# A change to a kernel

A Trainium2 kernel in Tile for eight cores. Each change is traced through the code before it is run; then its result is given, and at the end why.

## The inputs

From the reference program:

~~~python
kernel_name = 'mk_perceiver_d1_seqx_r8_bc90d6'
~~~

The reference program's inputs, by name, type and shape, before any split over the cores:

~~~text
x: bfloat16 [1, 128, 256]
ctx_1024: bfloat16 [1, 2048, 128]
L0_xattn_Wq: bfloat16 [256, 2048]
L0_xattn_Wk: bfloat16 [128, 2048]
L0_xattn_Wv: bfloat16 [128, 2048]
L0_xattn_Wo: bfloat16 [2048, 256]
L0_xattn_gq: bfloat16 [128]
L0_xattn_gk: bfloat16 [128]
L0_attn_gamma: bfloat16 [256]
L0_attn_beta: bfloat16 [256]
L0_attn_W_in: bfloat16 [1024, 256]
L0_attn_W_out: bfloat16 [256, 512]
L0_attn_dt: bfloat16 [512]
L0_ffn_router_w: bfloat16 [16, 256]
L0_ffn_expert_bias: bfloat16 [16]
L0_ffn_gate_proj: bfloat16 [16, 256, 224]
L0_ffn_up_proj: bfloat16 [16, 256, 224]
L0_ffn_down_proj: bfloat16 [16, 224, 256]
~~~

## The kernel

This version passes the check below.

~~~python
from concourse import bass, mybir
from concourse.masks import make_identity
AF = mybir.ActivationFunctionType
ALU = mybir.AluOpType
AX = mybir.AxisListType
BF = mybir.dt.bfloat16
F32 = mybir.dt.float32
CORES = ("core_a", "core_b", "hbm")
GROUPS = [list(range(8))]
EPS = 1e-5
GMAX = 5.0
SLOW_ENGINES = (mybir.EngineType.PE, mybir.EngineType.DVE, mybir.EngineType.Activation, mybir.EngineType.Pool)
def input_shard_spec():
    return {
        "L0_xattn_Wq": (None, CORES),
        "L0_xattn_Wk": (None, CORES),
        "L0_xattn_Wv": (None, CORES),
        "L0_xattn_Wo": (CORES, None),
        "L0_attn_W_in": (CORES, None),
        "L0_attn_W_out": (CORES, None),
        "L0_ffn_router_w": (CORES, None),
        "L0_ffn_expert_bias": (CORES,),
        "L0_ffn_gate_proj": (CORES, None, None),
        "L0_ffn_up_proj": (CORES, None, None),
        "L0_ffn_down_proj": (CORES, None, None),
    }
def kernel(tc, ins, outs):
    nc = tc.nc
    with tc.sbuf_pool(name="sb", bufs=1) as sb, tc.psum_pool(name="ps", bufs=1) as ps:
        with tc.manual_schedule(), nc.allow_non_contiguous_dma("short vectors, one element a partition"):
            body(tc, nc, ins, outs[0], sb, ps)
def body(tc, nc, ins, out, sb, ps):
    ins = {k: v[tuple(slice(None) for _ in v.shape)] for k, v in ins.items()}
    V, S, G, T = nc.vector, nc.scalar, nc.gpsimd, nc.tensor
    cnt = [0]
    BUFS = {"ks": 5, "ss": 1, "oT0": 1, "oT1": 1}
    def sbt(shape, dt, name):
        return sb.tile(shape, dt, name=name)
    def pst(shape, dt, tag):
        cnt[0] += 1
        return ps.tile(shape, dt, name=f"{tag}_{cnt[0]}", tag=tag, bufs=BUFS[tag])
    def flat(ap):
        return ap.rearrange("p a b -> p (a b)")
    S.preload_act_table_set("natural_log_exp_and_others")
    x_sb = sbt([128, 256], BF, "x_sb")
    ctx = [sbt([128, 4, 128], BF, f"ctx{g}") for g in range(4)]
    wq = sbt([128, 2, 256], BF, "wq")
    wk = sbt([128, 256], BF, "wk")
    wv = sbt([128, 256], BF, "wv")
    wo = sbt([128, 2, 256], BF, "wo")
    win = sbt([128, 256], BF, "win")
    wout = sbt([32, 512], BF, "wout")
    gp = sbt([128, 2, 2, 224], BF, "gp")
    up = sbt([128, 2, 2, 224], BF, "up")
    dp = sbt([112, 2, 2, 256], BF, "dp")
    rw = sbt([2, 256], BF, "rw")
    wt = sbt([128, 266], BF, "wt")
    gcol = sbt([128, 2], BF, "gcol")
    gam = sbt([128, 2], BF, "gam")
    bet = sbt([128, 2], BF, "bet")
    dtc = sbt([128, 4], BF, "dtc")
    ctx_v = ins["ctx_1024"][0].rearrange("(p n) c -> p n c", p=128)
    D = nc.sync.dma_start
    zer = sbt([128, 192], BF, "zer")
    V.memset(zer[:], 0.0)
    V.memset(wt[:, 256:266], 0.0)
    D(out=ctx[0][:], in_=ctx_v[:, 0:4, :])
    D(out=wk[:], in_=ins["L0_xattn_Wk"])
    D(out=ctx[1][:], in_=ctx_v[:, 4:8, :])
    D(out=x_sb[:], in_=ins["x"][0])
    D(out=wq[:], in_=ins["L0_xattn_Wq"].rearrange("(k p) n -> p k n", p=128))
    for g in range(2, 4):
        D(out=ctx[g][:], in_=ctx_v[:, 4 * g:4 * g + 4, :])
    D(out=wv[:], in_=ins["L0_xattn_Wv"])
    D(out=wo[:], in_=ins["L0_xattn_Wo"].rearrange("(h p) n -> p h n", p=128))
    D(out=dtc[:], in_=ins["L0_attn_dt"].rearrange("(c p) -> p c", p=128))
    D(out=win[:], in_=ins["L0_attn_W_in"])
    D(out=wout[:], in_=ins["L0_attn_W_out"])
    D(out=rw[:], in_=ins["L0_ffn_router_w"])
    D(out=wt[0:1, 260:262], in_=ins["L0_ffn_expert_bias"].unsqueeze(0))
    D(out=gam[:], in_=ins["L0_attn_gamma"].rearrange("(k p) -> p k", p=128))
    D(out=bet[:], in_=ins["L0_attn_beta"].rearrange("(k p) -> p k", p=128))
    for e in range(2):
        D(out=gp[:, e], in_=ins["L0_ffn_gate_proj"][e].rearrange("(k p) i -> p k i", p=128))
        D(out=up[:, e], in_=ins["L0_ffn_up_proj"][e].rearrange("(k p) i -> p k i", p=128))
        D(out=dp[:, e], in_=ins["L0_ffn_down_proj"][e].rearrange("(s p) d -> p s d", p=112))
    ident = sbt([128, 128], BF, "ident")
    make_identity(nc, ident[:])
    G.dma_start(out=gcol[:, 0:1], in_=ins["L0_xattn_gq"].unsqueeze(1))
    G.dma_start(out=gcol[:, 1:2], in_=ins["L0_xattn_gk"].unsqueeze(1))
    ss = pst([128, 512], F32, "ss")
    def warm(n, cols=190):
        for _ in range(n):
            T.matmul(ss[:, 320:320 + cols], lhsT=zer[:, 0:128], rhs=zer[:, 0:cols], start=True, stop=True, skip_group_check=True)
    warm(12, cols=192)
    eps_t = sbt([128, 1], F32, "eps_t")
    V.memset(eps_t[:], EPS)
    ek_t = sbt([128, 1], F32, "ek_t")
    V.memset(ek_t[:], 128.0 * EPS)
    eps2_t = sbt([128, 1], F32, "eps2_t")
    V.memset(eps2_t[:], EPS * EPS)
    one_bf = sbt([128, 128], BF, "one_bf")
    V.memset(one_bf[:], 1.0)
    w128 = sbt([128, 128], BF, "w128")
    V.memset(w128[:], 1.0 / 128.0)
    w256 = sbt([128, 128], BF, "w256")
    V.memset(w256[:], 1.0 / 256.0)
    sel = sbt([128, 16], BF, "sel")
    with nc.allow_low_precision("sums of one 1 and seven 0"):
        V.tensor_reduce(out=sel[:], in_=ident[:].rearrange("p (r t) -> p t r", t=16), axis=AX.X, op=ALU.add)
    def lnrs(out_ap, in_ap, name, scale=1.0, bias=None):
        tmp = sbt(list(out_ap.shape), F32, name)
        S.activation(tmp[:], in_ap, AF.Ln, scale=scale, **({} if bias is None else {"bias": bias}))
        S.activation(out_ap, tmp[:], AF.Exp, scale=-0.5)
    own = sbt([128, 8], BF, "own")
    with nc.allow_low_precision("sums of one 1 and zeros"):
        V.tensor_reduce(out=own[:], in_=ident[:].rearrange("p (r t) -> p r t", t=16), axis=AX.X, op=ALU.add)
    ctxT = [sbt([128, 4, 128], BF, f"ctxT{g}") for g in range(4)]
    sq = [sbt([128, 4, 128], BF, f"sq{u}") for u in range(8)]
    kb = [sbt([128, 512], BF, f"kb{u}") for u in range(8)]
    lk = sbt([128, 32], F32, "lk")
    rk = sbt([128, 32], F32, "rk")
    pT = sbt([128, 8, 512], BF, "pT")
    sc = sbt([128, 8, 512], F32, "sc")
    st = sbt([128, 6], F32, "st")
    mv = sbt([128, 2], F32, "mv")
    xc = sbt([128, 256], BF, "xc")
    wkT = sbt([128, 2, 128], BF, "wkT")
    xcT = sbt([128, 2, 128], BF, "xcT")
    tv = sbt([128, 1], F32, "tv")
    dg = sbt([128, 128], BF, "dg")
    gqk = sbt([128, 1], F32, "gqk")
    gqc = sbt([128, 1], F32, "gqc")
    psq = sbt([128, 2, 128], BF, "psq")
    pg = sbt([128, 2, 128], BF, "pg")
    rql = sbt([128, 2, 128], F32, "rql")
    rq = sbt([128, 2, 128], F32, "rq")
    qp = sbt([128, 2, 128], BF, "qp")
    x8 = sbt([128, 257], F32, "x8")
    rs = sbt([128, 2], F32, "rs")
    prs = sbt([128, 2], BF, "prs")
    nrs = sbt([128, 2], BF, "nrs")
    wvT = sbt([128, 2, 128], BF, "wvT")
    w2 = sbt([128, 2, 257], BF, "w2")
    rd = sbt([128, 2], F32, "rd")
    oTs = sbt([128, 2, 128], BF, "oTs")
    y0 = sbt([128, 257], F32, "y0")
    yb = sbt([128, 257], BF, "yb")
    wi_all = sbt([128, 8, 266], BF, "wi_all")
    wo_all = sbt([128, 4, 8, 32], BF, "wo_all")
    wts = sbt([128, 4, 32], BF, "wts")
    dminb = sbt([128, 1], BF, "dminb")
    dallb = sbt([1, 1], BF, "dallb")
    dmc = sbt([128, 1], F32, "dmc")
    edt = sbt([128, 4], F32, "edt")
    sdt = sbt([128, 1], F32, "sdt")
    sdtb = sbt([128, 1], BF, "sdtb")
    P = {}
    def op_bn(): V.bn_stats(st[:], x_sb[:])
    def op_agg(): V.bn_aggr(mv[:], st[:])
    def op_xc(): V.tensor_scalar(out=xc[:], in0=x_sb[:], scalar1=mv[:, 0:1], scalar2=None, op0=ALU.subtract)
    def pair_t(key, src):
        P[key] = pst([128, 2, 128], BF, "ks")
        for h in range(2):
            T.transpose(P[key][:, h, :], src[:, h * 128:(h + 1) * 128], ident[:])
    def op_xcT_t(): pair_t("xcT", xc)
    def op_xcT_e(): V.tensor_copy(out=xcT[:], in_=P["xcT"][:])
    def op_wkT_t(): pair_t("wkT", wk)
    def op_wkT_e(): V.tensor_copy(out=wkT[:], in_=P["wkT"][:])
    def op_pmm():
        P["p"] = pst([128, 2, 128], F32, "oT1")
        for h in range(2):
            for k in range(2):
                T.matmul(P["p"][:, h, :], lhsT=wq[:, k, h * 128:(h + 1) * 128], rhs=xcT[:, k, :], start=(k == 0), stop=(k == 1))
    def op_psq(): S.activation(psq[:], P["p"][:], AF.Square)
    def op_tv(): G.tensor_scalar(out=tv[:], in0=mv[:, 1:2], scalar1=EPS, scalar2=128.0 * EPS, op0=ALU.add, op1=ALU.mult)
    def op_dg(): G.tensor_scalar(out=dg[:], in0=ident[:], scalar1=tv[:], scalar2=None, op0=ALU.mult)
    def op_qs():
        P["qs"] = pst([128, 2, 128], F32, "oT0")
        T.matmul(P["qs"][:], lhsT=w128[:], rhs=psq[:], start=True, stop=False)
        T.matmul(P["qs"][:], lhsT=w128[:], rhs=dg[:].unsqueeze(1).to_broadcast([128, 2, 128]), start=False, stop=True)
    def op_rql(h): S.activation(rql[:, h], P["qs"][:, h], AF.Ln)
    def op_rqe(h): S.activation(rq[:, h], rql[:, h], AF.Exp, scale=-0.5)
    def op_gqk(): G.tensor_tensor(out=gqk[:], in0=gcol[:, 0:1], in1=gcol[:, 1:2], op=ALU.mult)
    def op_gcl(): G.tensor_scalar(out=gqc[:], in0=gqk[:], scalar1=GMAX, scalar2=-GMAX, op0=ALU.min, op1=ALU.max)
    def op_pg(): V.tensor_scalar(out=pg[:], in0=P["p"][:], scalar1=gqc[:], scalar2=None, op0=ALU.mult)
    def op_qr():
        P["qr"] = pst([128, 2, 128], F32, "oT1")
        for h in range(2):
            T.matmul(P["qr"][:, h, :], lhsT=wkT[:, h, :], rhs=pg[:, h, :], start=True, stop=True)
    def op_qp(h): V.tensor_tensor(out=qp[:, h], in0=P["qr"][:, h], in1=rq[:, h], op=ALU.mult)
    def op_tr(g):
        P["tr", g] = pst([128, 4, 128], BF, "ks")
        for n in range(4):
            T.transpose(P["tr", g][:, n, :], ctx[g][:, n, :], ident[:])
    def op_tre(g):
        if g in (1,):
            S.activation(ctxT[g][:], P["tr", g][:], AF.Copy)
        else:
            V.tensor_copy(out=ctxT[g][:], in_=P["tr", g][:])
    def op_k(u):
        h, g = divmod(u, 4)
        P["k", u] = pst([128, 512], F32, "ks")
        T.matmul(P["k", u][:], lhsT=wk[:, h * 128:(h + 1) * 128], rhs=flat(ctxT[g][:]), start=True, stop=True)
    def op_sq(u): S.activation(flat(sq[u][:]), P["k", u][:], AF.Square)
    def op_kc(u): V.tensor_copy(out=kb[u][:], in_=P["k", u][:])
    def op_kp(u): G.tensor_tensor(out=flat(sq[u][:]), in0=kb[u][:], in1=kb[u][:], op=ALU.mult)
    def op_ks(u):
        for n in range(4):
            T.matmul(ss[:, u * 4 + n:u * 4 + n + 1], lhsT=sq[u][:, n, :], rhs=one_bf[:, 0:1], start=True, stop=True, skip_group_check=True)
    def op_kl(a, b): S.activation(lk[:, 4 * a:4 * b], ss[:, 4 * a:4 * b], AF.Ln, bias=ek_t[:])
    def op_ke(a, b): S.activation(rk[:, 4 * a:4 * b], lk[:, 4 * a:4 * b], AF.Exp, scale=-0.5)
    def op_sc(u):
        h, g = divmod(u, 4)
        P["s", u] = pst([128, 4, 128], F32, "ks")
        for n in range(4):
            T.matmul(P["s", u][:, n, :], lhsT=ctxT[g][:, n, :], rhs=qp[:, h, :], start=True, stop=True)
    def op_ed(u):
        for n in range(4):
            S.activation(pT[:, u, n * 128:(n + 1) * 128], P["s", u][:, n, :], AF.Exp, scale=rk[:, 4 * u + n:4 * u + n + 1])
    def op_pm(u):
        V.tensor_tensor(
            out=sc[:, u, :].rearrange("p (n t) -> p n t", n=4), in0=P["s", u][:],
            in1=rk[:, 4 * u:4 * u + 4].unsqueeze(2).to_broadcast([128, 4, 128]), op=ALU.mult)
    def op_ex(a, b): S.activation(pT[:, a:b, :], sc[:, a:b, :], AF.Exp)
    def op_pv(u):
        h, g = divmod(u, 4)
        if g == 0:
            P["o", h] = pst([128, 512], F32, f"oT{h}")
        o = P["o", h]
        for n in range(4):
            first, last = g == 0 and n == 0, g == 3 and n == 3
            p = pT[:, u, n * 128:(n + 1) * 128]
            T.matmul(o[:, 0:128], lhsT=ctx[g][:, n, :], rhs=p, start=first, stop=last, skip_group_check=True)
            T.matmul(o[:, 128:129], lhsT=p, rhs=one_bf[:, 0:1], start=False, stop=last, skip_group_check=True)
    def op_wvT_t(): pair_t("wvT", wv)
    def op_wvT_e(): V.tensor_copy(out=wvT[:], in_=P["wvT"][:])
    def op_tree():
        prev, n = wo[:], 128
        while n:
            half = rs[:].unsqueeze(2) if n == 1 else sbt([128, 2, n], F32, f"wot{n}")[:]
            G.tensor_tensor(out=half, in0=prev[:, :, 0:n], in1=prev[:, :, n:2 * n], op=ALU.add)
            prev, n = half, n // 2
        G.tensor_scalar(out=prs[:], in0=rs[:], scalar1=1.0 / 256.0, scalar2=None, op0=ALU.mult)
        G.tensor_scalar(out=nrs[:], in0=rs[:], scalar1=-1.0 / 256.0, scalar2=None, op0=ALU.mult)
    def op_w2(h):
        P["w2", h] = pst([128, 257], F32, "ks")
        w = P["w2", h]
        T.matmul(w[:, 0:256], lhsT=wvT[:, h, :], rhs=wo[:, h, :], start=True, stop=False, skip_group_check=True)
        T.matmul(w[:, 0:256], lhsT=wvT[:, h, :], rhs=nrs[:, h:h + 1].to_broadcast([128, 256]), start=False, stop=True, skip_group_check=True)
        T.matmul(w[:, 256:257], lhsT=wvT[:, h, :], rhs=prs[:, h:h + 1], start=False, stop=True, skip_group_check=True)
    def op_w2e(h):
        if h == 0:
            S.activation(w2[:, h, :], P["w2", h][:], AF.Copy)
        else:
            V.tensor_copy(out=w2[:, h, :], in_=P["w2", h][:])
    def op_x8(): G.tensor_scalar(out=x8[:, 0:256], in0=x_sb[:], scalar1=mv[:, 0:1], scalar2=0.125, op0=ALU.subtract, op1=ALU.mult)
    def op_x8m(): G.tensor_scalar(out=x8[:, 256:257], in0=mv[:, 0:1], scalar1=0.125, scalar2=None, op0=ALU.mult)
    def op_rd(h): V.reciprocal(rd[:, h:h + 1], P["o", h][:, 128:129])
    def op_oTs(h): S.activation(oTs[:, h], P["o", h][:, 0:128], AF.Copy)
    def op_y(h):
        P["y", h] = pst([128, 257], F32, "ks")
        T.matmul(P["y", h][:], lhsT=oTs[:, h], rhs=w2[:, h, :], start=True, stop=True)
    def op_Y0(): V.scalar_tensor_tensor(out=y0[:], in0=P["y", 0][:], scalar=rd[:, 0:1], in1=x8[:], op0=ALU.mult, op1=ALU.add)
    def op_YB(): V.scalar_tensor_tensor(out=yb[:], in0=P["y", 1][:], scalar=rd[:, 1:2], in1=y0[:], op0=ALU.mult, op1=ALU.add)
    def op_wt_t():
        P["wt"] = pst([128, 260], BF, "ks")
        for k in range(2):
            T.transpose(P["wt"][:, k * 128:(k + 1) * 128], win[:, k * 128:(k + 1) * 128], ident[:])
            T.transpose(P["wt"][:, 256 + 2 * k:258 + 2 * k], rw[:, k * 128:(k + 1) * 128], ident[0:2, 0:2])
    def op_wt_e(): V.tensor_copy(out=wt[:, 0:260], in_=P["wt"][:])
    def op_wo_t():
        P["wo"] = pst([128, 4, 32], BF, "ks")
        for c in range(4):
            T.transpose(P["wo"][:, c, :], wout[:, c * 128:(c + 1) * 128], ident[0:32, 0:32])
    def op_wo_e(): S.activation(wts[:], P["wo"][:], AF.Copy)
    def op_wos():
        for c in range(4):
            T.matmul(ss[:, 56 + c:57 + c], lhsT=wout[:, c * 128:(c + 1) * 128], rhs=one_bf[0:32, 0:1], start=True, stop=True, skip_group_check=True)
    def op_wo_r(): V.tensor_copy(out=wt[:, 262:266], in_=ss[:, 56:60])
    def op_AG():
        with tc.collective(replica_groups=GROUPS, shared_outs=[wi_all[:], wo_all[:]], sems=1) as cc:
            inc = cc.remote_dma_broadcast_einops(wi_all[:], wt[:], remote_sem=cc.sems[0], repeat="R p f -> S p R f")
            inc += cc.remote_dma_broadcast_einops(wo_all[:], wts[:], remote_sem=cc.sems[0], repeat="R p c d -> S p c R d")
            cc.wait_inc(cc.sems[0], inc, acquire=[wi_all[:], wo_all[:]])
    nmb = sbt([128, 4, 128], BF, "nmb")
    pmw = sbt([128, 4], BF, "pmw")
    def op_wmean():
        a = wi_all[:, :, 262:266]
        for n in (4, 2, 1):
            t = sbt([128, n, 4], F32, f"wm{n}")
            G.tensor_tensor(out=t[:], in0=a[:, 0:n, :], in1=a[:, n:2 * n, :], op=ALU.add)
            a = t
        G.tensor_scalar(out=nmb[:], in0=a[:, 0, :].unsqueeze(2).to_broadcast([128, 4, 128]), scalar1=-1.0 / 256.0, scalar2=None, op0=ALU.mult)
        G.tensor_scalar(out=pmw[:], in0=a[:, 0, :], scalar1=1.0 / 256.0, scalar2=None, op0=ALU.mult)
    def op_dmin(): V.tensor_reduce(out=dminb[:], in_=dtc[:], axis=AX.X, op=ALU.min)
    def op_dmt():
        P["dm"] = pst([1, 128], BF, "ks")
        T.transpose(P["dm"][:], dminb[:], ident[:])
    def op_dall(): V.tensor_reduce(out=dallb[:], in_=P["dm"][:], axis=AX.X, op=ALU.min)
    def op_dmb(): T.matmul(ss[:, 40:41], lhsT=one_bf[0:1, :], rhs=dallb[:], start=True, stop=True, skip_group_check=True)
    def op_dmc(): V.tensor_copy(out=dmc[:], in_=ss[:, 40:41])
    def op_edt(): S.activation(edt[:], dtc[:], AF.Exp, scale=-1.0, bias=dmc[:], accum_out=sdt[:])
    def op_sdtb(): V.tensor_copy(out=sdtb[:], in_=sdt[:])
    ind = sbt([128, 1], BF, "ind")
    flag = sbt([1, 1], mybir.dt.int32, "flag")
    R = {}
    def op_ind(): G.tensor_tensor(out=ind[:], in0=gqk[:], in1=gqc[:], op=ALU.subtract)
    def op_fsum(): T.matmul(ss[0:1, 44:45], lhsT=ind[:], rhs=ind[:], start=True, stop=True, skip_group_check=True)
    def op_flag(): V.tensor_scalar(out=flag[:], in0=ss[0:1, 44:45], scalar1=0.0, scalar2=None, op0=ALU.is_gt)
    yr = sbt([128, 257], BF, "yr")
    def exchange_y(load=False):
        with tc.collective(replica_groups=GROUPS, shared_outs=[yr[:]], sems=1, stream="b") as cc:
            inc = cc.remote_dma_broadcast_einops(yr[:], yb[:], remote_sem=cc.sems[0], rearrange="R (S t) f -> S (R t) f")
            if load:
                R["over"] = nc.values_load(flag[0:1, 0:1], engines=SLOW_ENGINES, min_val=0, max_val=1)
            cc.wait_inc(cc.sems[0], inc, acquire=[yr[:]])
    def slow():
        w = ss[:, 64:320]
        wh = w.rearrange("p (h i) -> p h i", h=2)
        pgs = sbt([128, 256], BF, "pgs")
        qs = sbt([128, 256], BF, "qslow")
        scs = sbt([128, 16, 256], F32, "scs")
        pts = sbt([128, 16, 256], BF, "pts")
        mxb = sbt([128, 2, 128], BF, "mxb")
        mcol = sbt([128, 2], F32, "mcol")
        sums = sbt([128, 256], F32, "sums")
        sumb = sbt([128, 2, 256], BF, "sumb")
        of = sbt([128, 256], F32, "oslow")
        ob_ = sbt([128, 256], BF, "obslow")
        yst = sbt([128, 6], F32, "yst")
        ymv = sbt([128, 2], F32, "ymv")
        trp = ss[:, 64:192].bitcast(BF)
        def mm(out, lhsT, rhs, start=True, stop=True):
            T.matmul(out, lhsT=lhsT, rhs=rhs, start=start, stop=stop, skip_group_check=True)
        with tc.If(R["over"] != 0):
            for h in range(2):
                for k in range(2):
                    mm(wh[:, h], wq[:, k, h * 128:(h + 1) * 128], xcT[:, k, :], k == 0, k == 1)
            V.tensor_scalar(out=pgs[:], in0=w, scalar1=gqk[:], scalar2=None, op0=ALU.mult)
            for h in range(2):
                mm(wh[:, h], wkT[:, h, :], pgs[:, h * 128:(h + 1) * 128])
            V.tensor_tensor(out=qs[:], in0=w, in1=flat(rq[:]), op=ALU.mult)
            for n in range(16):
                mm(w, ctxT[n // 4][:, n % 4, :], qs[:])
                V.tensor_tensor(
                    out=scs[:, n].rearrange("p (h i) -> p h i", h=2), in0=wh,
                    in1=rk[:].rearrange("p (h n) -> p h n", h=2)[:, :, n:n + 1].to_broadcast([128, 2, 128]), op=ALU.mult)
            V.tensor_reduce(out=flat(mxb[:]), in_=scs[:].rearrange("p n c -> p c n"), axis=AX.X, op=ALU.max)
            for h in range(2):
                T.transpose(trp[:, h * 128:(h + 1) * 128], mxb[:, h], ident[:])
            V.tensor_reduce(out=mcol[:], in_=trp.rearrange("p (h j) -> p h j", h=2), axis=AX.X, op=ALU.max)
            V.tensor_tensor(out=mxb[:], in0=ident[:].unsqueeze(1).to_broadcast([128, 2, 128]),
                            in1=mcol[:].unsqueeze(2).to_broadcast([128, 2, 128]), op=ALU.mult)
            mm(w, one_bf[:], flat(mxb[:]))
            V.tensor_tensor(out=scs[:], in0=scs[:], in1=w.unsqueeze(1).to_broadcast([128, 16, 256]), op=ALU.subtract)
            S.activation(pts[:], scs[:], AF.Exp)
            for n in range(16):
                mm(w, ctx[n // 4][:, n % 4, :], pts[:, n], n == 0, n == 15)
            V.tensor_copy(out=of[:], in_=w)
            V.tensor_reduce(out=sums[:], in_=pts[:].rearrange("p n c -> p c n"), axis=AX.X, op=ALU.add)
            V.tensor_copy(out=sumb[:, 0], in_=sums[:])
            V.tensor_tensor(out=sumb[:, 1], in0=sums[:], in1=sumb[:, 0], op=ALU.subtract)
            for j in range(2):
                mm(w, one_bf[:], sumb[:, j], j == 0, j == 1)
            V.reciprocal(sums[:], w)
            V.tensor_tensor(out=ob_[:], in0=of[:], in1=sums[:], op=ALU.mult)
            for h in range(2):
                mm(wh[:, h], wv[:, h * 128:(h + 1) * 128], ob_[:, h * 128:(h + 1) * 128])
            V.tensor_copy(out=pgs[:], in_=w)
            for h in range(2):
                mm(w, pgs[:, h * 128:(h + 1) * 128], wo[:, h, :], h == 0, h == 1)
            V.bn_stats(yst[:], w)
            V.bn_aggr(ymv[:], yst[:])
            V.scalar_tensor_tensor(out=yb[:, 0:256], in0=w, scalar=ymv[:, 0:1], in1=x8[:, 0:256], op0=ALU.subtract, op1=ALU.add)
            V.tensor_tensor(out=yb[:, 256:257], in0=x8[:, 256:257], in1=ymv[:, 0:1], op=ALU.add)
            exchange_y()
    ops = {k[3:]: f for k, f in locals().items() if k.startswith("op_")}
    for name in """
        tr:0 wkT_t tre:0 tr:1 bn gqk k:0 wkT_e gcl tre:1 agg ind xc k:4 tv sq:0 x8 tr:3 sq:4 k:1 dg tre:3 ks:0
        xcT_t sq:1 tr:2 tree xcT_e k:3 kl:0:1 tre:2 k:7 sq:3 pmm dmin k:2 kc:7 psq wvT_t ks:3 sq:2 fsum ks:4
        pg qs k:6 ke:0:1 flag rql:0 wvT_e k:5 rql:1 kc:6 rqe:0 qr ks:2 sq:5 wos wt_t qp:0 wo_t rqe:1 ks:1 ks:5
        wt_e wo_e sc:0 qp:1 kp:7 kl:1:3 sc:1 kl:3:6 pm:0 ke:1:3 sc:2 ke:3:6 ed:1 sc:3 sc:5 pm:2 kp:6 sc:4 ks:7
        pm:3 ex:0:1 w2:0 sc:6 ex:2:3 pm:4 x8m ks:6 pv:0 kl:6:8 pm:5 ex:3:4 sc:7 pv:1 ke:6:8 wo_r pv:2 ex:4:6
        AG pm:6 pv:3 pm:7 w2:1 ex:6:7 pv:4 w2e:1 ex:7:8 pv:5 rd:0 pv:6 oTs:0 w2e:0 pv:7 y:0 oTs:1 Y0 y:1 rd:1
        YB
    """.split():
        base, *args = name.split(":")
        (warm if base == "warm" else ops[base])(*map(int, args))
    exchange_y(load=True)
    def bc(ap):
        return ap.unsqueeze(1).to_broadcast([128, 2, 16])
    def bk(ap):
        return ap.unsqueeze(2).to_broadcast([128, 2, 16])
    for name in ("dmt", "dall", "dmb", "dmc", "edt", "sdtb"):
        ops[name]()
    for c in range(8):
        for k in range(2):
            T.matmul(ss[:, 48 + c:49 + c], lhsT=wi_all[:, c, k * 128:(k + 1) * 128], rhs=bet[:, k:k + 1], start=(k == 0), stop=(k == 1), skip_group_check=True)
    pb = sbt([128, 8], F32, "pb")
    V.tensor_copy(out=pb[:], in_=ss[:, 48:56])
    slow()
    op_wmean()
    x1s = [pst([128, 2, 16], F32, "ks") for _ in range(2)]
    for t_ in x1s:
        for k in range(2):
            T.matmul(t_[:, k, :], lhsT=yr[:, k * 128:(k + 1) * 128], rhs=sel[:], start=True, stop=True)
    x1b_ps, x1_ps = x1s
    sq1 = sbt([128, 2, 16], BF, "sq1x")
    S.activation(sq1[:], x1b_ps[:], AF.Square)
    xg1 = sbt([128, 2, 16], BF, "xg1")
    V.tensor_tensor(out=xg1[:], in0=x1_ps[:], in1=bk(gam[:]), op=ALU.mult)
    dsum = pst([128, 1], F32, "oT0")
    T.matmul(dsum[:], lhsT=one_bf[:], rhs=sdtb[:], start=True, stop=True)
    rdt = sbt([128, 1], F32, "rdt")
    V.reciprocal(rdt[:], dsum[:])
    dtw = sbt([128, 4], F32, "dtw")
    V.tensor_scalar(out=dtw[:], in0=edt[:], scalar1=rdt[:], scalar2=None, op0=ALU.mult)
    v_ps = pst([128, 16], F32, "oT1")
    for k in range(2):
        T.matmul(v_ps[:], lhsT=w256[:], rhs=sq1[:, k], start=(k == 0), stop=(k == 1))
    p_ps = pst([128, 8, 16], F32, "ks")
    for c in range(8):
        for k in range(2):
            T.matmul(p_ps[:, c, :], lhsT=wi_all[:, c, k * 128:(k + 1) * 128], rhs=xg1[:, k, :], start=(k == 0), stop=(k == 1))
    ra = sbt([128, 16], F32, "ra")
    lnrs(ra[:], v_ps[:], "ral", scale=1.0 + EPS, bias=eps2_t[:])
    ro = sbt([128, 16], F32, "ro")
    lnrs(ro[:], v_ps[:], "rol", bias=eps_t[:])
    pr = sbt([128, 8, 16], F32, "pr")
    V.tensor_tensor(out=pr[:], in0=p_ps[:], in1=ra[:].unsqueeze(1).to_broadcast([128, 8, 16]), op=ALU.mult)
    pp = sbt([128, 8, 16], F32, "pp")
    V.tensor_tensor(out=pp[:], in0=pr[:], in1=pb[:].unsqueeze(2).to_broadcast([128, 8, 16]), op=ALU.add)
    cl = sbt([128, 2, 64], F32, "cl")
    V.tensor_scalar(out=flat(cl[:]), in0=flat(pp[:]), scalar1=15.0, scalar2=-15.0, op0=ALU.min, op1=ALU.max)
    zg = sbt([128, 64], F32, "zg")
    V.tensor_tensor(out=zg[:], in0=flat(pp[:, 0:4, :]), in1=cl[:, 1, :], op=ALU.mult)
    zd = sbt([128, 4, 16], F32, "zd")
    V.tensor_tensor(out=zd[:], in0=zg[:].rearrange("p (c t) -> p c t", c=4), in1=dtw[:].unsqueeze(2).to_broadcast([128, 4, 16]), op=ALU.mult)
    eu = sbt([128, 128], F32, "eu")
    S.activation(eu[:], flat(cl[:]), AF.Exp, scale=-1.0)
    lu = sbt([128, 2, 64], F32, "lu")
    S.activation(flat(lu[:]), eu[:], AF.Ln, bias=1.0)
    xa = sbt([128, 2, 16], F32, "xa")
    V.scalar_tensor_tensor(out=xa[:], in0=bc(ro[:]), scalar=1.0, in1=x1_ps[:], op0=ALU.add, op1=ALU.mult)
    ls = sbt([128, 64], F32, "ls")
    V.tensor_tensor(out=ls[:], in0=lu[:, 0, :], in1=lu[:, 1, :], op=ALU.add)
    sg = sbt([128, 64], F32, "sg")
    S.activation(sg[:], ls[:], AF.Exp, scale=-1.0)
    hm = sbt([128, 4, 16], BF, "hm")
    V.tensor_tensor(out=flat(hm[:]), in0=flat(zd[:]), in1=sg[:], op=ALU.mult)
    warm(16)
    mo_ps = pst([128, 2, 16], F32, "ks")
    for c in range(4):
        T.matmul(mo_ps[:], lhsT=nmb[:, c, :], rhs=hm[:, c, :].unsqueeze(1).to_broadcast([128, 2, 16]), start=(c == 0), stop=False, skip_group_check=True)
    for k in range(2):
        for c in range(4):
            T.matmul(mo_ps[:, k, :], lhsT=flat(wo_all[:, c, 4 * k:4 * k + 4, :]), rhs=hm[:, c, :], start=False, stop=(c == 3), skip_group_check=True)
    x2 = sbt([128, 2, 16], F32, "x2")
    V.tensor_tensor(out=x2[:], in0=mo_ps[:], in1=xa[:], op=ALU.add)
    sq2 = sbt([128, 2, 16], BF, "sq2x")
    S.activation(sq2[:], x2[:], AF.Square)
    warm(3)
    m_ps = pst([128, 16], F32, "oT0")
    for k in range(2):
        T.matmul(m_ps[:], lhsT=w256[:], rhs=sq2[:, k], start=(k == 0), stop=(k == 1))
    r3 = sbt([128, 16], F32, "r3")
    lnrs(r3[:], m_ps[:], "r3l", bias=eps_t[:])
    S.preload_act_table_set("silu_and_others")
    x3n = sbt([128, 2, 16], BF, "x3n")
    V.tensor_tensor(out=x3n[:], in0=x2[:], in1=bc(r3[:]), op=ALU.mult)
    x3r = sbt([128, 2, 8, 16], BF, "x3r")
    for k in range(2):
        V.tensor_copy(out=x3r[:, k], in_=x3n[:, k].unsqueeze(1).to_broadcast([128, 8, 16]))
    x3 = sbt([128, 2, 128], BF, "x3")
    with tc.collective(replica_groups=GROUPS, shared_outs=[x3[:]], sems=1) as cc:
        inc = cc.remote_dma_broadcast_einops(
            x3[:].rearrange("p k (r t) -> p k r t", r=8), x3n[:], remote_sem=cc.sems[0], repeat="R p k t -> S p k R t")
        cc.wait_inc(cc.sems[0], inc, acquire=[x3[:]])
    warm(7)
    lg_ps = pst([128, 16], F32, "ks")
    T.matmul(lg_ps[:].rearrange("p (r e) -> p r e", r=8), lhsT=one_bf[0:1, :], rhs=wi_all[0:1, :, 260:262], start=True, stop=False)
    for k in range(2):
        T.matmul(lg_ps[:].rearrange("p (r e) -> p r e", r=8), lhsT=x3r[:, k].rearrange("p r t -> p (r t)"),
                 rhs=wi_all[:, :, 256 + 2 * k:258 + 2 * k], start=False, stop=(k == 1))
    warm(3)
    m8 = sbt([128, 8], F32, "m8")
    V.max(m8[:], lg_ps[:])
    dl = sbt([128, 16], F32, "dl")
    V.tensor_scalar(out=dl[:], in0=lg_ps[:], scalar1=m8[:, 0:1], scalar2=None, op0=ALU.subtract)
    th = sbt([128, 16], F32, "th")
    S.activation(th[:], dl[:], AF.Tanh, scale=0.5)
    mk = sbt([128, 16], F32, "mk")
    V.tensor_scalar(out=mk[:], in0=lg_ps[:], scalar1=m8[:, 3:4], scalar2=None, op0=ALU.is_ge)
    x2h = sbt([128, 2, 2, 16], BF, "x2h")
    V.tensor_copy(out=x2h[:, 0], in_=x2[:])
    V.tensor_tensor(out=x2h[:, 1], in0=x2[:], in1=x2h[:, 0], op=ALU.subtract)
    n16 = sbt([128, 16], F32, "n16")
    V.tensor_scalar(out=n16[:], in0=th[:], scalar1=-1.0, scalar2=1.0, op0=ALU.mult, op1=ALU.add)
    i16 = sbt([128, 16], F32, "i16")
    V.reciprocal(i16[:], n16[:])
    o_ps = [pst([128, 256], F32, "oT0"), pst([128, 128], F32, "oT1"), pst([128, 128], F32, "ks")]
    g_ps = [pst([112, 2, 128], F32, "ks"), pst([112, 2, 128], F32, "ks")]
    u_ps = [pst([112, 2, 128], F32, "ks"), pst([112, 2, 128], F32, "ks")]
    def proj(dst, w, e):
        for s in range(2):
            for k in range(2):
                T.matmul(dst[:, s, :], lhsT=w[:, e, k, s * 112:(s + 1) * 112], rhs=x3[:, k, :], start=(k == 0), stop=(k == 1))
    proj(g_ps[0], gp, 0)
    proj(g_ps[1], gp, 1)
    proj(u_ps[0], up, 0)
    proj(u_ps[1], up, 1)
    sl = [sbt([112, 2, 128], F32, f"sl{e}") for e in range(2)]
    ac = [sbt([112, 2, 128], BF, f"ac{e}") for e in range(2)]
    fo = sbt([128, 512], BF, "fo")
    for e in range(2):
        S.activation(sl[e][:], g_ps[e][:], AF.Silu)
    for e in range(2):
        V.tensor_tensor(out=ac[e][:], in0=u_ps[e][:], in1=sl[e][:], op=ALU.mult)
    mi = sbt([128, 16], F32, "mi")
    V.tensor_tensor(out=mi[:], in0=mk[:], in1=i16[:], op=ALU.mult)
    e16 = sbt([128, 16], F32, "e16")
    d4 = sbt([128, 1], F32, "d4")
    V.scalar_tensor_tensor(out=e16[:], in0=th[:], scalar=1.0, in1=mi[:], op0=ALU.add, op1=ALU.mult, accum_out=d4[:])
    for e, lo, hi, o in ((0, 0, 256, o_ps[0]), (1, 0, 128, o_ps[1]), (1, 128, 256, o_ps[2])):
        for j in range(2):
            T.matmul(o[:], lhsT=ac[e][:, j, :], rhs=dp[:, e, j, lo:hi], start=(j == 0), stop=(j == 1))
    S.activation(fo[:, 0:256], o_ps[0][:], AF.Copy)
    V.tensor_copy(out=fo[:, 256:384], in_=o_ps[1][:])
    S.activation(fo[:, 384:512], o_ps[2][:], AF.Copy)
    fr = sbt([128, 512], BF, "fr")
    with tc.collective(replica_groups=GROUPS, shared_outs=[fr[:]], sems=1, stream="b") as cc:
        inc = cc.remote_dma_broadcast_einops(fr[:], fo[:], remote_sem=cc.sems[0], rearrange="R (S t) f -> S (R t) f")
        cc.wait_inc(cc.sems[0], inc, acquire=[fr[:]])
    rd4 = sbt([128, 1], F32, "rd4")
    V.reciprocal(rd4[:], d4[:])
    eo = sbt([128, 8, 2], F32, "eo")
    V.tensor_tensor(out=eo[:], in0=e16[:].rearrange("p (r e) -> p r e", r=8), in1=own[:].unsqueeze(2).to_broadcast([128, 8, 2]), op=ALU.mult)
    eown = sbt([128, 2], F32, "eown")
    V.tensor_reduce(out=eown[:], in_=eo[:].rearrange("p r e -> p e r"), axis=AX.X, op=ALU.add)
    selw = [sbt([128, 16], BF, f"selw{e}") for e in range(2)]
    for e in range(2):
        V.tensor_scalar(out=selw[e][:], in0=sel[:], scalar1=eown[:, e:e + 1], scalar2=rd4[:], op0=ALU.mult, op1=ALU.mult)
    fin = [pst([16, 128], F32, "ks") for _ in range(2)]
    for k in range(2):
        for j in range(2):
            T.matmul(fin[k][:], lhsT=x2h[:, j, k, :], rhs=ident[:], start=(j == 0), stop=False)
        T.matmul(fin[k][:], lhsT=sel[:], rhs=yr[:, 256:257].to_broadcast([128, 128]), start=False, stop=False)
        for c in range(4):
            T.matmul(fin[k][:], lhsT=hm[:, c, :], rhs=pmw[:, c:c + 1].to_broadcast([128, 128]), start=False, stop=False)
    ob = sbt([16, 256], BF, "ob")
    for k in range(2):
        for e in range(2):
            T.matmul(fin[k][:], lhsT=selw[e][:], rhs=fr[:, e * 256 + k * 128:e * 256 + k * 128 + 128], start=False, stop=(e == 1))
    V.tensor_copy(out=ob[:, 0:128], in_=fin[0][:])
    S.activation(ob[:, 128:256], fin[1][:], AF.Copy)
    og = sbt([16, 8, 256], BF, "og")
    with tc.collective(replica_groups=GROUPS, shared_outs=[og[:]], sems=1) as cc:
        inc = cc.remote_dma_broadcast_einops(og[:], ob[:], remote_sem=cc.sems[0], repeat="R p f -> S p R f")
        cc.wait_inc(cc.sems[0], inc, acquire=[og[:]])
    D(out=out[0].rearrange("(r t) f -> t r f", r=8), in_=og[:])
~~~

## The check

Each version is built for the chip and then run in the instruction-level simulator with its race detector on. The run must end, and the outputs must be finite and agree with the reference within bounds. A version can fail by a data race, a semaphore race, a deadlock, NaN or inf, wrong values, a read of memory that it has not written, or a refusal by the build. The simulator fills memory that was never written with NaN and refuses most reads of bytes that still belong to an earlier tile. Tile gives a tile its slot at its first write; tiles of one tag take their slots in the order in which the code first writes them, while other ready work may be reordered; a deadlock over slots is found when the kernel is built.

## Change 1, to the kernel above

~~~diff
--- before.py
+++ after.py
@@ -382,8 +382,8 @@
         pg qs k:6 ke:0:1 flag rql:0 wvT_e k:5 rql:1 kc:6 rqe:0 qr ks:2 sq:5 wos wt_t qp:0 wo_t rqe:1 ks:1 ks:5
         wt_e wo_e sc:0 qp:1 kp:7 kl:1:3 sc:1 kl:3:6 pm:0 ke:1:3 sc:2 ke:3:6 ed:1 sc:3 sc:5 pm:2 kp:6 sc:4 ks:7
         pm:3 ex:0:1 w2:0 sc:6 ex:2:3 pm:4 x8m ks:6 pv:0 kl:6:8 pm:5 ex:3:4 sc:7 pv:1 ke:6:8 wo_r pv:2 ex:4:6
-        AG pm:6 pv:3 pm:7 w2:1 ex:6:7 pv:4 w2e:1 ex:7:8 pv:5 rd:0 pv:6 oTs:0 w2e:0 pv:7 y:0 oTs:1 Y0 y:1 rd:1
-        YB
+        AG pm:6 pv:3 pm:7 w2:1 dmt ex:6:7 pv:4 w2e:1 ex:7:8 pv:5 rd:0 dall pv:6 oTs:0 w2e:0 pv:7 dmb y:0 oTs:1
+        edt dmc Y0 y:1 rd:1 YB sdtb
     """.split():
         base, *args = name.split(":")
         (warm if base == "warm" else ops[base])(*map(int, args))
@@ -392,13 +392,13 @@
         return ap.unsqueeze(1).to_broadcast([128, 2, 16])
     def bk(ap):
         return ap.unsqueeze(2).to_broadcast([128, 2, 16])
-    for name in ("dmt", "dall", "dmb", "dmc", "edt", "sdtb"):
-        ops[name]()
     for c in range(8):
         for k in range(2):
             T.matmul(ss[:, 48 + c:49 + c], lhsT=wi_all[:, c, k * 128:(k + 1) * 128], rhs=bet[:, k:k + 1], start=(k == 0), stop=(k == 1), skip_group_check=True)
     pb = sbt([128, 8], F32, "pb")
     V.tensor_copy(out=pb[:], in_=ss[:, 48:56])
+    dsum = pst([128, 1], F32, "ks")
+    T.matmul(dsum[:], lhsT=one_bf[:], rhs=sdtb[:], start=True, stop=True)
     slow()
     op_wmean()
     x1s = [pst([128, 2, 16], F32, "ks") for _ in range(2)]
@@ -410,8 +410,6 @@
     S.activation(sq1[:], x1b_ps[:], AF.Square)
     xg1 = sbt([128, 2, 16], BF, "xg1")
     V.tensor_tensor(out=xg1[:], in0=x1_ps[:], in1=bk(gam[:]), op=ALU.mult)
-    dsum = pst([128, 1], F32, "oT0")
-    T.matmul(dsum[:], lhsT=one_bf[:], rhs=sdtb[:], start=True, stop=True)
     rdt = sbt([128, 1], F32, "rdt")
     V.reciprocal(rdt[:], dsum[:])
     dtw = sbt([128, 4], F32, "dtw")
~~~

### Trace

1. Hunks in order.
- Hunk 1: the name list gains `dmt`, `dall`, `dmb`, `edt`, `dmc`, `sdtb` among the pv, y and YB steps. They touch PSUM tag "ks" (`P["dm"]`), `ss[:, 40:41]`, and SBUF `dallb`, `dmc`, `edt`, `sdt`, `sdtb`.
- Hunk 2: the loop `for name in ("dmt", "dall", "dmb", "dmc", "edt", "sdtb")` goes away. `dsum` moves ahead of `slow()` and takes tag "ks" instead of "oT0".
- Hunk 3: the old `dsum` allocation and matmul are removed; `V.reciprocal(rdt[:], dsum[:])` stays.

2. Does `dmt` have its input and a slot? `op_dmt` transposes `dminb`, written by `dmin` early in the list (after `pmm`), so its input exists. The "ks" first writes leading up to it are sc:3, sc:5, sc:4, w2:0, sc:6, sc:7, w2:1, dm. With 5 bufs, a place is free for dm once sc:4 and the "ks" tiles before it are released. The reader of sc:4 is `pm:4`, two rows earlier in the list, so the place can be freed.

3. Do the later "ks" tiles close a cycle? Five "ks" tiles before y:0 stands w2:0, whose reader `w2e:0` stands before `y:0`. Five before y:1 stands sc:6, read by `pm:6`. Five before dsum stands sc:7, read by `pm:7`. Five before the x1s pair stand w2:1 (`w2e:1`) and dm (`dall`). Five before p_ps stands y:0 (`Y0`), and five before mo_ps stands y:1 (`YB`). Five before lg_ps stands dsum, whose last reader `V.reciprocal(rdt[:], dsum[:])` is written long before it. Every release precedes the claim in the code, so no slot deadlock appears.

4. Does tag "oT0" miss its `dsum`? Its sequence becomes qs, `P["o", 0]`, m_ps, o_ps[0]. m_ps needs `rd:0` and `oTs:0` to be done, and both stand in the list. That is satisfied.

5. `dmb` runs `T.matmul(ss[:, 40:41], ..., start=True, stop=True)` between `pv:7` and `y:0`. Could its start flag spoil a group open in the ss bank? The Trainium skill's PSUM page says that `first_mm` clears bits, not data, over the bank and the written quadrants. The matmuls into ss up to here (ks, wos, fsum, warm) are each single with start and stop. The two-step `ss[:, 48 + c:49 + c]` groups come later, after `exchange_y`. Nothing is open, and rk, `wt[:, 262:266]` and flag have already been read from data that stays intact. The input `dallb` is written by `dall`, which stands before `dmb`.

6. Now the order of the tail. The removed loop ran dmb, dmc, edt. The new text reads `pv:7 dmb y:0 oTs:1` and then `edt dmc Y0 y:1 rd:1 YB sdtb`. So `op_edt` is traced before `op_dmc`. Is the swap only cosmetic? `op_edt` is `S.activation(edt[:], dtc[:], AF.Exp, scale=-1.0, bias=dmc[:], accum_out=sdt[:])`, which reads all 128 values of `dmc` as the bias. `op_dmc` is `V.tensor_copy(out=dmc[:], in_=ss[:, 40:41])`.

7. Does any other line write `dmc` first? The tile is made by `dmc = sbt([128, 1], F32, "dmc")`, with no memset. A search of the printed code finds only `op_dmc` as writer, and it is called once, after `edt`. Dependencies are drawn from the order in which the code issues accesses. A read traced before the write gives no read-after-write edge; at most the later copy becomes a write after that read. Nothing therefore delays `edt` until `dmb` has produced its value in ss.

8. What does `edt` then meet? The first write gives a tile its slot, and `dmc` has had none when `edt` is issued. Its bytes are unwritten: at build time a tile without a first write, in the simulator NaN fill. Numerically, exp(-dt + NaN) would give NaN in `edt`, `sdt`, `sdtb`, `dsum`, `rdt` and `dtw`, then `zd` and the outputs. The root is the read itself, on every schedule.

9. The remaining places: `sdtb` after `edt` keeps its producer in front, and `dsum` reads `sdtb` after the list, so its order is right. `dsum` sits before `tc.If` in `slow()` and is read after it; the branch writes only `ss` in PSUM, so dsum's bank is untouched. Operands keep their engines and memories: the dall and dmc copies on Vector from PSUM and the `edt` activation on Scalar from SBUF.

10. Weighing: slots, banks and the moved `dsum` hold up. The one fault is `edt` consuming `dmc` before its only write, certain whatever the timing. It should be met as a read of never-written memory, ahead of any NaN in an output; a refusal phrased by the builder is a lesser possibility. The forecast is failure by G.

Verdict before the run: it reads memory that it has not written, or goes out of bounds (chance of passing: 3 in 100).

### Result

The version read memory that it had not written, or went out of bounds.

~~~text
concourse.bass_interp.WorkerFailure: Worker process crashed during simulation: 1 (exit code 1), 2 (exit code 1), 3 (exit code 1), 4 (exit code 1), 5 (exit code 1), 6 (exit code 1), 7 (exit code 1), 8 (exit code 1)
Worker 1 raised RuntimeError: Attempt to read data for sbuf tensor dmc_237 (id: 83) accessed memory that's uninitialized
(The other workers' errors are in this exception's `raised`, and on stderr.)
~~~

## Trying a fix

Steps 6 to 8 of the trace found this fault. The message's `dmc_237` is the tile made by `dmc = sbt([128, 1], F32, "dmc")`, and its uninitialized read is the `bias=dmc[:]` of `op_edt`, listed as `edt dmc`. The repair must put the only writer, `op_dmc`, in front.

~~~diff
--- before.py
+++ after.py
@@ -384,5 +384,5 @@
         pm:3 ex:0:1 w2:0 sc:6 ex:2:3 pm:4 x8m ks:6 pv:0 kl:6:8 pm:5 ex:3:4 sc:7 pv:1 ke:6:8 wo_r pv:2 ex:4:6
         AG pm:6 pv:3 pm:7 w2:1 dmt ex:6:7 pv:4 w2e:1 ex:7:8 pv:5 rd:0 dall pv:6 oTs:0 w2e:0 pv:7 dmb y:0 oTs:1
-        edt dmc Y0 y:1 rd:1 YB sdtb
+        dmc edt Y0 y:1 rd:1 YB sdtb
     """.split():
         base, *args = name.split(":")
~~~

With `dmc` before `edt`, the copy from `ss[:, 40:41]` follows `dmb`, and the activation gets a true dependency on a written bias. The swap adds no tile and no claim, so the order of the "ks" tiles is unchanged. The remaining risk is a fault of the moved `dsum` or `dmt` that the crash hid; the slot order and the single matmuls into `ss` make that small. Chance of passing: 93 in 100.

The patched version passed the check.

The run confirms that, with `dmc edt` in the list, the version passes the check; it was not run on a chip. The patch cures the fault: the activation now waits for a bias that has been written. It adds no order beyond that true dependency and gives up no part of the change. The moved `dsum` and the spread `dmt`, `dall`, `dmb` passed with it, though no run tested any of them alone. The printed code shows no other place to mend.

## Why change 1 failed

The deciding rule is that a version can fail by a read of memory that it has not written; it comes from the check's statement. A read issued before the only write gets no edge from it. In the kernel before the change, the loop order `"dmb", "dmc", "edt"` protected these lines.

The failing version was not run on a chip, but a chip would be exposed to the fault too: the Trainium skill's ScalarE page gives `func(scale * in + bias)`, so leftover bytes would enter the exponent. A bias that differs between partitions does not cancel in the division by the sum over all partitions, so `dtw` would be wrong wherever the leftover bytes differ in that way.

The trace in hindsight. The forecast was right. Steps 6 to 8 decided it and hold. Recounted, step 2's order of tiles holds: sc:4, w2:0, sc:6, sc:7, w2:1 are the five "ks" tiles before dm. Its "two rows earlier in the list" is false: `pm:4` stands in the row directly above the one with `dmt`. It still precedes `dmt`, so the conclusion stands. Step 3's pairs also hold as a count of five "ks" tiles back, through lg_ps after dsum, and the patched version, which keeps that order of tiles, was built and passed.

Step 9 is false in "the dall and dmc copies on Vector from PSUM": `op_dall` is a `V.tensor_reduce` with `ALU.min`; only `op_dmc` is a copy. Its conclusion on engine and memory stands.

The result settles step 10's doubt about a refusal by the builder: the program was built, and the simulator stopped at the read. No step rested on left-out lines. The trace named no second fault, and the run of the patched version showed none.

To carry over. When a block of small steps is spread through an ordered name list, check for each read that the bytes it takes are still written by a step that stands before it, including reads through an activation's `bias`.
